# A change to a kernel

A Trainium2 kernel in raw Bass. Each change is traced through the code before it is run; then its result is given, and at the end why.

## The inputs

From the reference program:

~~~python
kernel_name = 'mk_xattn_ffn_d2_seqx_r8_77e9d5'
~~~

The reference program's inputs, by name, type and shape:

~~~text
x: float32 [4, 256, 256]
itok_BxS_13_99985: int32 [4, 256]
ctx_2048: float32 [4, 256, 256]
L0_ffn_weight: bfloat16 [256, 256]
L1_xattn_Wq: float32 [256, 256]
L1_xattn_bq: float32 [256]
L1_xattn_Wkv: float32 [256, 512]
L1_xattn_bkv: float32 [512]
L1_xattn_Wp: float32 [256, 256]
L1_xattn_bp: float32 [256]
L1_ffn_weight: float32 [256, 256]
L1_ffn_bias: float32 [256]
~~~

## The kernel

This version passes the check below. Parts that the changes do not touch are left out, as marked.

~~~python
from contextlib import ExitStack
import concourse.bass as bass
from concourse import mybir
P = 128
F32 = mybir.dt.float32
BF16 = mybir.dt.bfloat16
I16 = mybir.dt.int16
I32 = mybir.dt.int32
ALU = mybir.AluOpType
ACT = mybir.ActivationFunctionType
AX = mybir.AxisListType
EPS = 1e-5
ROUND = 1.5 * 2.0 ** 23
# ... lines 14 to 18 left out
PARTS = 3
def build(nc, x, tok, ctx_in, w8, wq, bq, wkv, bkv, wp, bp, wt, bt, out):
    T = x.shape[0] * x.shape[1]
    D = x.shape[2]
    NT = T // P
    NK = ctx_in.shape[0] * ctx_in.shape[1]
    KT = NK // P
    E = ctx_in.shape[0]
    C = D // P
    H = 16
    HD = D // H
    NP = H // 2
    PER = VOCAB // E
    SCALE = 1.0 / HD ** 0.5
    assert (T, D, NK, E) == (1024, 256, 1024, 4)
    x_v = x.rearrange("b s d -> (b s) d").rearrange("(p t) d -> p t d", t=NT)
    out_v = out.rearrange("b s d -> (b s) d").rearrange("(p t) d -> p t d", t=NT)
    tok_v = tok.rearrange("b s -> (b s)").rearrange("(p t) -> p t", t=NT)
    ctx_v = ctx_in.rearrange("e r d -> (e r) d").rearrange("(r p) d -> p r d", p=P)
    with ExitStack() as st:
        def sb(name, shape, dt=F32):
            return st.enter_context(nc.sbuf_tensor(name, shape, dt))
        def sem(name):
            return st.enter_context(nc.semaphore(name))
        xs = sb("xs", [P, NT, D])
        hs = sb("hs", [P, NT, D])
# ... lines 45 to 50 left out
        wq_s = sb("wq_s", [P, C, D])
        wp_s = sb("wp_s", [P, C, D])
# ... lines 53 to 55 left out
        bq_b = sb("bq_b", [P, D])
        bp_b = sb("bp_b", [P, D])
        bt_b = sb("bt_b", [P, D])
        identf = sb("identf", [P, P])
        identb = sb("identb", [P, P], BF16)
        onesf = sb("onesf", [P, P])
        half = sb("half", [P, NT])
        kv = sb("kv", [P, KT, 2 * D])
        kmax = sb("kmax", [P, KT, H])
        kscale = sb("kscale", [P, KT, H])
        kinv = sb("kinv", [P, KT, H])
# ... lines 67 to 73 stand in the diff
        vdiag = sb("vdiag", [P, C, P])
        vscale = sb("vscale", [P, D])
        vinv = sb("vinv", [P, D])
        vq = sb("vq", [P, KT, D])
# ... lines 78 to 91 left out
        wtT = sb("wtT", [P, C, D])
        stats = sb("stats", [P, NT, 6])
        mv = sb("mv", [P, NT, 2])
        vareps = sb("vareps", [P, NT])
        rstd = sb("rstd", [P, NT])
        nmr = sb("nmr", [P, NT])
        hT = sb("hT", [P, 2, C, P])
# ... lines 99 to 110 left out
        G = 2
        NG = NT // G
        ft = sb("ft", [P, 2, G * D])
        fe = sb("fe", [P, 2, G * D])
# ... lines 115 to 154 stand in the diff
        TRB = [4, 5]
        KVB = [6, 7]
# ... lines 157 to 164 stand in the diff
        idents = sem("idents")
        consts = sem("consts")
        dve_done, act_done, pool_done = sem("dve_done"), sem("act_done"), sem("pool_done")
        ctxT_full, ctxT_d, ctxT_a = sem("ctxT_full"), sem("ctxT_d"), sem("ctxT_a")
        kv_full, kv_ready = sem("kv_full"), sem("kv_ready")
        wide_full, wide_used = sem("wide_full"), sem("wide_used")
        stats_ready, rstd_ready, h_ready = sem("stats_ready"), sem("rstd_ready"), sem("h_ready")
        hT_full, hT_ready = sem("hT_full"), sem("hT_ready")
        z_full, z_sel = sem("z_full"), sem("z_sel")
        sig_ready, gu_ready, guT_full, guT_ready = sem("sig_ready"), sem("gu_ready"), sem("guT_full"), sem("guT_ready")
        y_full, x1_ready = sem("y_full"), sem("x1_ready")
        st2, rstd2, h2_ready = sem("st2"), sem("rstd2"), sem("h2_ready")
        kinv_ready, kn_ready, kround, kd_ready = sem("kinv_ready"), sem("kn_ready"), sem("kround"), sem("kd_ready")
        khi, krest1, kmid, krest2, klo = sem("khi"), sem("krest1"), sem("kmid"), sem("krest2"), sem("klo")
        vmax_ready, vdiag_ready, vinv_ready = sem("vmax_ready"), sem("vdiag_ready"), sem("vinv_ready")
        vn_ready, vals_ready = sem("vn_ready"), sem("vals_ready")
        w_ready = sem("w_ready")
        keysT_full, keysT_ready = sem("keysT_full"), sem("keysT_ready")
        hmax_ready, hinv_ready = sem("hmax_ready"), sem("hinv_ready")
        ft_ready, h8_ready, h8T_full, h8T_ready = sem("ft_ready"), sem("h8_ready"), sem("h8T_full"), sem("h8T_ready")
# ... lines 185 to 197 stand in the diff
        DM = sum(dve_moves(u) for u in range(H))
        AM = H - DM
        def moved(eng, t, u):
            if dve_moves(u):
# ... lines 202 to 223 stand in the diff
            for g in range(2):
                sp.dma_start(ctx[:, 4 * g:4 * g + 4, :], ctx_v[:, 4 * g:4 * g + 4, :]).then_inc(ld_ctx[g], 16)
            sp.dma_start(wkv_s[:, :, :], wkv.rearrange("(c p) n -> p c n", p=P)).then_inc(ld_wkv, 16)
            sp.dma_start(w8_s[:, :, :], w8.rearrange("(c p) n -> p c n", p=P)).then_inc(ld_w8, 16)
            sp.dma_start(wt_s[:, :, :], wt.rearrange("(c p) n -> p c n", p=P)).then_inc(ld_wt, 16)
            sp.dma_start(wq_s[:, :, :], wq.rearrange("(c p) n -> p c n", p=P)).then_inc(ld_wq, 16)
            sp.dma_start(wp_s[:, :, :], wp.rearrange("(c p) n -> p c n", p=P)).then_inc(ld_wp, 16)
            for b_s, b in ((bq_b, bq), (bp_b, bp), (bt_b, bt)):
# ... lines 232 to 238 stand in the diff
            n = [0]
            def step(ins):
                n[0] += 1
                ins.then_inc(pool_done, 1)
                pool.wait_ge(pool_done, n[0])
            g = nc.gpsimd
            g.memset(identf[:, :], 0.0).then_inc(consts, 1)
            g.memset(identb[:, :], 0.0).then_inc(consts, 1)
            g.memset(onesf[:, :], 1.0).then_inc(consts, 1)
            g.memset(half[:, :], -0.5).then_inc(consts, 1)
            pool.wait_ge(consts, 4)
            for m in (identf, identb):
# ... lines 251 to 257 stand in the diff
                step(g.tensor_tensor(nm, mean, rs, ALU.mult))
                g.tensor_scalar(nm, nm, -1.0, None, ALU.mult).then_inc(signal, 1)
            pool.wait_ge(stats_ready, 1)
            inverse_root(mv[:, :, 0], mv[:, :, 1], vareps[:, :], rstd[:, :], nmr[:, :], half[:, :], rstd_ready)
            def keys_and_values(s):
                kk = kv[:, :, 0:D].rearrange("p r (h d) -> p r h d", d=HD)
                def wide(a):
                    return a[:, :, :].unsqueeze(3).broadcast_to([P, KT, H, HD])
                if s == 0:
                    pool.wait_ge(kinv_ready, 1)
                    g.tensor_tensor(kq[:, :, :, :], kk, wide(kinv), ALU.mult).then_inc(kn_ready, 1)
                if s == 1:
                    pool.wait_ge(kround, 1)
                    g.tensor_tensor(krest[:, :, :, :], kq[:, :, :, :], wide(kscale), ALU.mult).then_inc(kd_ready, 1)
                k3 = krest[:, :, :, :].rearrange("p r h d -> p (r h) d")
                if s == 2:
                    pool.wait_ge(khi, 1)
                    g.tensor_tensor(k3, k3, ksplit[:, :, 0, :], ALU.subtract).then_inc(krest1, 1)
                if s == 3:
                    pool.wait_ge(kmid, 1)
                    g.tensor_tensor(k3, k3, ksplit[:, :, 1, :], ALU.subtract).then_inc(krest2, 1)
                if s == 4:
                    pool.wait_ge(vinv_ready, 1)
                    g.tensor_tensor(vq[:, :, :], kv[:, :, D:2 * D],
                                    vinv[:, :].unsqueeze(1).broadcast_to([P, KT, D]), ALU.mult).then_inc(vn_ready, 1)
            for s in range(NT):
                if s < 5:
                    keys_and_values(s)
# ... lines 286 to 339 stand in the diff
            act.dma_start(xs[:, :, :], x_v).then_inc(ld_x, 16)
            act.dma_start(tokens[:, :], tok_v).then_inc(ld_tok, 16)
            act.dma_start(bkv_b[:, :], bkv.partition_broadcast(P)).then_inc(ld_bkv, 16)
            for g in range(2):
                act.wait_ge(ctxT_full, 2 * g + 2)
                a.copy(ctxT[:, 1, 512 * g:512 * g + 512], ps[:, 2 * g + 1, :]).then_inc(ctxT_a, 1)
            act.wait_ge(rstd_ready, 1)
            for t in range(NT):
                a.activation(hs[:, t, :], xs[:, t, :], ACT.Identity, bias=nmr[:, t:t + 1],
                             scale=rstd[:, t:t + 1]).then_inc(h_ready, 1)
            def copy_hT(t):
# ... lines 351 to 353 left out
                a.copy(hT[:, t % 2, :, :], ps[:, TRB[0], 0:D].rearrange("p (c q) -> p c q", c=C)).then_inc(hT_ready, 1)
            def copy_guT(t):
# ... lines 356 to 358 left out
                a.copy(guT[:, t % 2, :, :], ps[:, TRB[1], 0:D].rearrange("p (c q) -> p c q", c=C)).then_inc(guT_ready, 1)
            def second_norm(t):
                act.wait_ge(rstd2, t + 1)
                a.activation(hs[:, t, :], xs[:, t, :], ACT.Identity, bias=nmr[:, t:t + 1],
                             scale=rstd[:, t:t + 1]).then_inc(h2_ready, 1)
            def key_parts(s):
                k3 = krest[:, :, :, :].rearrange("p r h d -> p (r h) d")
                for i, (need, done) in enumerate(((kd_ready, khi), (krest1, kmid), (krest2, klo))):
                    if s == 3 + i:
                        act.wait_ge(need, 1)
                        a.copy(ksplit[:, :, i, :], k3).then_inc(done, 1)
            copy_hT(0)
            for s in range(NT + 1):
# ... lines 372 to 379 left out
                    a.activation(sig[:, s % 2, :], zsel[:, s % 2, :], ACT.Sigmoid).then_inc(sig_ready, 1)
                if s >= 2:
# ... lines 382 to 390 stand in the diff
                    act.wait_ge(h8_ready, g - 1)
                a.activation(ft[:, g % 2, :], hs[:, G * g:G * g + G, :].rearrange("p t d -> p (t d)"), ACT.Copy,
                             scale=hinv[:, 0:1]).then_inc(ft_ready, 1)
            scale_ft(0)
            for g in range(NG):
                if g + 1 < NG:
                    scale_ft(g + 1)
                act.wait_ge(h8T_full, g + 1)
                a.copy(h8T[:, g % 2, :, :].rearrange("p c q -> p (c q)"),
                       ps[:, 6 + g % 2, :].bitcast(BF16)[:, 0:G * D]).then_inc(h8T_ready, 1)
                act.wait_ge(o8_full, g + 1)
# ... lines 402 to 430 stand in the diff
                    act.wait_ge(t_full, i + 1)
                    if i >= 2:
# ... lines 433 to 440 stand in the diff
                    if u >= 1:
# ... lines 442 to 458 stand in the diff
            n = [0]
            def step(ins):
                n[0] += 1
                ins.then_inc(dve_done, 1)
                dve.wait_ge(dve_done, n[0])
            dve.wait_ge(ld_x, 16)
            for t in range(NT):
                last = v.bn_stats(stats[:, t, :], xs[:, t, :])
# ... lines 467 to 484 left out
            for r in range(KT):
                dve.wait_ge(kv_full, r + 1)
                v.tensor_tensor(kv[:, r, :], ps[:, KVB[r % 2], :], bkv_b[:, :], ALU.add).then_inc(kv_ready, 1)
# ... lines 488 to 504 left out
            def background(s):
                if s == 0:
                    v.tensor_reduce(vmax[:, :], kv[:, :, D:2 * D].rearrange("p r c -> p c r"), AX.X, ALU.max,
                                    apply_absolute_value=True).then_inc(vmax_ready, 1)
                    dve.wait_ge(ld_w8, 16)
                    v.tensor_reduce(wamax[:, :], w8_s[:, :, :], AX.XY, ALU.max,
                                    apply_absolute_value=True).then_inc(w_ready, 1)
# ... lines 512 to 522 left out
                if s == 2:
                    wide_wait()
                    wide_free(v.tensor_copy(vscale[:, :], ps[:, 7, 0:D]))
                    v.reciprocal(vinv[:, :], vscale[:, :]).then_inc(vinv_ready, 1)
                if s == 3:
                    wide_wait()
                    wide_free(v.tensor_reduce(w1[:, 0:1], ps[0:1, 7, 0:P], AX.X, ALU.max))
                    v.tensor_scalar(w1[:, 1:2], w1[:, 0:1], 1.0 / E4M3_MAX, 1e-12, ALU.mult, ALU.max).then_inc(w_ready, 1)
# ... lines 531 to 536 left out
                if s == 5:
# ... lines 538 to 541 left out
                    v.tensor_scalar(vals[:, :, :], vq[:, :, :], ROUND, ROUND, ALU.add, ALU.subtract).then_inc(vals_ready, 1)
                if s == 6:
                    dve.wait_ge(ld_wt, 16)
                    step(v.tensor_reduce(thr[:, :], wt_s[:, :, :], AX.X, ALU.add, apply_absolute_value=True))
                    v.tensor_scalar(nthr[:, :], thr[:, :], 1.0 / D, -0.7, ALU.mult, ALU.mult)
                    step(v.tensor_scalar(thr[:, :], thr[:, :], 1.0 / D, 0.7, ALU.mult, ALU.mult))
                    for c in range(C):
                        last = v.tensor_scalar(wlow[:, c, :], wt_s[:, c, :], nthr[:, c:c + 1], None, ALU.is_lt)
                    step(last)
                    for c in range(C):
# ... lines 552 to 557 stand in the diff
            def largest_h(t):
                dve.wait_ge(h2_ready, t + 1)
                v.tensor_reduce(hmax[:, t:t + 1], hs[:, t, :], AX.X, ALU.max,
                                apply_absolute_value=True).then_inc(hmax_ready, 1)
            def add_experts(t):
                dve.wait_ge(y_full, t + 1)
                for e in range(E):
                    step(v.scalar_tensor_tensor(xs[:, t, :], Y[:, e, :], mask[:, e, t:t + 1], xs[:, t, :],
                                                ALU.mult, ALU.add))
                step(v.bn_stats(stats[:, t, :], xs[:, t, :]))
                v.bn_aggr(mv[:, t, :], stats[:, t, :]).then_inc(st2, 1)
            for s in range(NT + 1):
                if s < NT:
# ... lines 571 to 573 left out
                    for e in range(1, E):
                        ins = v.scalar_tensor_tensor(zs, Z[:, e, :], mask[:, e, s:s + 1], zs, ALU.mult, ALU.add)
# ... lines 576 to 579 left out
                    v.tensor_tensor(zz[:, s % 2, :], zs, zs, ALU.mult).then_inc(dve_done, 1)
# ... lines 581 to 585 left out
                    v.tensor_tensor(gu[:, s % 2, :], zz[:, s % 2, :], sig[:, s % 2, :], ALU.mult).then_inc(gu_ready, 1)
# ... lines 587 to 589 left out
                    largest_h(s - 3)
                if s < NT:
# ... lines 592 to 597 stand in the diff
            wide_free(v.tensor_reduce(h1[:, 0:1], ps[0:1, 7, 0:P], AX.X, ALU.max))
            v.tensor_scalar(h1[:, 1:2], h1[:, 0:1], 1.0 / E4M3_MAX, 1e-12, ALU.mult, ALU.max).then_inc(hmax_ready, 1)
            wide_wait()
            wide_free(v.tensor_copy(hscale[:, :], ps[:, 7, 0:1]))
            v.tensor_tensor(sab[:, :], hscale[:, :], w8scale[:, :], ALU.mult)
            v.reciprocal(hinv[:, :], hscale[:, :]).then_inc(hinv_ready, 1)
            def add_o8(g):
                dve.wait_ge(o8_ready, g + 1)
                xg = xs[:, G * g:G * g + G, :].rearrange("p t d -> p (t d)")
                v.tensor_tensor(xg, xg, o8[:, g % 2, :], ALU.add).then_inc(x2_ready, 1)
            for g in range(NG):
                dve.wait_ge(ft_ready, g + 1)
                if g >= 2:
                    dve.wait_ge(h8T_full, g - 1)
                fp8_round(ft[:, g % 2, :], fe[:, g % 2, :], h8[:, g % 2, :], h8_ready)
# ... lines 613 to 645 stand in the diff
                if i >= 4:
                    dve.wait_ge(bias_ready, i - 3)
                v.tensor_reduce(nmax[:, u % 4:u % 4 + 1],
                                     ps[:, 2 * (i % NS):2 * (i % NS) + 2, :].rearrange("p a n -> p (a n)"),
                                     AX.X, ALU.max, negate=True).then_inc(max_ready, 1)
            def head_move(t, u):
                if dve_moves(u):
                    i = t * H + u
                    dve.wait_ge(t_full, i + 1)
                    if i >= 2:
# ... lines 656 to 692 stand in the diff
                    if u >= 2:
# ... lines 694 to 719 stand in the diff
            pe.wait_ge(idents, 2)
            for g in range(2):
                pe.wait_ge(ld_ctx[g], 16)
                for c in range(C):
                    for r in range(4):
                        last = m.transpose(ps[:, 2 * g + c, r * P:(r + 1) * P], ctx[:, 4 * g + r, c * P:(c + 1) * P],
                                           identf[:, :])
# ... lines 727 to 812 left out
            pe.wait_ge(consts, 6)
            pe.wait_ge(guT_ready, NT)
            k4 = ksplit[:, :, :, :].rearrange("p (r j a) s d -> p r j (a s d)", r=KT, a=2)
# ... lines 816 to 821 stand in the diff
            pe.wait_ge(hmax_ready, NT + 1)
            pe.wait_ge(wide_used, 6)
            m.transpose(ps[0:1, 7, 0:P], hmax1[:, 0:1], identf[:, :]).then_inc(wide_full, 1)
            pe.wait_ge(hmax_ready, NT + 2)
            m.matmul(ps[:, 7, 0:1], onesf[0:1, :], h1[:, 1:2], start=True, stop=True).then_inc(wide_full, 1)
            pe.wait_ge(wide_used, 8)
            for g in range(NG):
# ... lines 829 to 832 left out
                for c in range(G * C):
                    last = m.transpose(h8t[:, c * P:(c + 1) * P], h8[:, g % 2, c * P:(c + 1) * P], identb[:, :])
                last.then_inc(h8T_full, 1)
                pe.wait_ge(h8T_ready, g + 1)
                if g >= 2:
                    pe.wait_ge(o8_ready, g - 1)
                for i in range(G):
                    for c in range(C):
# ... lines 841 to 881 stand in the diff
                i = t * H + u
                pe.wait_ge(exp_done, i + 1)
                if i >= 1:
                    moved(pe, *divmod(i - 1, H))
                for k in range(KT):
                    last = m.transpose(T_all[:, k * P:(k + 1) * P], prob[:, u % 2, k * P:(k + 1) * P].bitcast(BF16), identb[:, :])
# ... lines 888 to 909 stand in the diff
                for u in range(H):
                    turn(t, u)
                    if u + NS < H:
                        scores(t, u + NS)
                    elif t + 1 < NT:
                        scores(t + 1, u + NS - H)
                    if u >= 1:
# ... lines 917 to 934 stand in the diff
    import numpy as np
    import concourse.bacc as bacc
# ... lines 937 to 939 left out
    for name in _NAMES:
        a = np.ascontiguousarray(inputs[name])
        arrays[f"in_{name}"] = a
        args.append(nc.dram_tensor(f"in_{name}", a.shape, mybir.dt.from_np(a.dtype), kind="ExternalInput").ap())
# ... lines 944 to 948 left out
~~~

## The check

Each version is built for the chip and then run in the instruction-level simulator with its race detector on. The run must end, and the outputs must be finite and agree with the reference within bounds. A version can fail by a data race, a semaphore race, a deadlock, NaN or inf, wrong values, a read of memory that it has not written, or a refusal by the build. The simulator fills memory that was never written with NaN and refuses most reads of bytes that still belong to an earlier tile. The race detector takes semaphore waits and drains, with what follows from them, as order. Queue order serves between TensorE's matmuls and transposes, except in the row-tile case below; on another engine it does not order a compute instruction's write after an earlier compute instruction's read, whatever the distance. It also counts as data races, when nothing orders them, two engines on one PSUM bank and 32-partition quadrant, reads included; two matmuls from different row tiles of one tiling mode into one bank and quadrant; and two Pool instructions in which different Q7 cores both read or both write the same 16 partitions, the cores being counted from each operand's start partition. A wait on an engine's compute instruction covers its earlier compute instructions. Most reads of SBUF or PSUM bytes last written under another tensor's name are refused, padding included.

## Change 1, to the kernel above

~~~diff
--- before.py
+++ after.py
@@ -67,7 +67,7 @@
         kq = sb("kq", [P, KT, H, HD])
         krest = sb("krest", [P, KT, H, HD])
         ksplit = sb("ksplit", [P, KT * H, 4, HD], BF16)
-        keysT = sb("keysT", [P, NP, NK], BF16)
+        keysT = sb("keysT", [P, H, NK], BF16)
         vmax = sb("vmax", [P, D])
         vmaxT = sb("vmaxT", [P, C])
         vscT = sb("vscT", [P, C])
@@ -115,40 +115,24 @@
         h8 = sb("h8", [P, 2, G * D], BF16)
         h8T = sb("h8T", [P, 2, G * C, P], BF16)
         o8 = sb("o8", [P, 2, G * D], BF16)
-        pst = sb("pst", [P, 6])
-        pmv = sb("pmv", [P, 2])
-        pve = sb("pve", [P, 1])
-        prs = sb("prs", [P, 1])
-        pnm = sb("pnm", [P, 1])
-        h3 = sb("h3", [P, D])
-        h3T = sb("h3T", [P, C, P])
-        qraw = sb("qraw", [P, D])
-        qmax = sb("qmax", [P, H])
-        qscale = sb("qscale", [P, 2, H])
-        qinv = sb("qinv", [P, H])
-        qn = sb("qn", [P, D])
-        qsplit = sb("qsplit", [P, H, 4, HD], BF16)
-        qT = sb("qT", [P, NP, P], BF16)
+        qraw = kq
+        qmax = sb("qmax", [P, NT, H])
+        qscale = sb("qscale", [P, NT, H])
+        qinv = sb("qinv", [P, NT, H])
+        qint = ksplit[:, :, :, :].rearrange("p (t h) s d -> p t h (s d)", h=H)
+        qT = kv[:, :, :].bitcast(BF16).rearrange("p t (j q) -> p t j q", q=P)
         nmax = sb("nmax", [P, 4])
         ebias = sb("ebias", [P, 4])
+        qcur = sb("qcur", [P, H])
         prob = sb("prob", [P, 2, NK], I16)
         probT = sb("probT", [P, 2, KT, P], BF16)
-        lsum = sb("lsum", [P, H])
+        lsum = sb("lsum", [P, NT, H])
         linv = sb("linv", [P, H])
-        att0 = sb("att0", [P, D])
-        att = sb("att", [P, D])
-        attT = sb("attT", [P, C, P])
-        x3b = sb("x3b", [P, D])
-        x3 = sb("x3", [P, D])
-        ost = sb("ost", [P, 6])
-        omv = sb("omv", [P, 2])
-        ove = sb("ove", [P, 1])
-        ors = sb("ors", [P, 1])
-        onm = sb("onm", [P, 1])
-        h4 = sb("h4", [P, D])
-        h4T = sb("h4T", [P, C, P])
-        x4b = sb("x4b", [P, D])
-        x4 = sb("x4", [P, D])
+        att = krest[:, :, :, :].rearrange("p t h d -> p t (h d)")
+        attT = sb("attT", [P, 2, C, P])
+        h4 = sb("h4", [P, 2, D])
+        x4b = sb("x4b", [P, 2, D])
+        x4 = vq
         ps = st.enter_context(nc.psum_tensor("ps", [P, 8, 512], F32))
         Z = ps[:, 0:2, :].rearrange("p a (e d) -> p (a e) d", d=D)
         Y = ps[:, 2:4, :].rearrange("p a (e d) -> p (a e) d", d=D)
@@ -157,8 +141,6 @@
         NS = 3
         T_all = ps[:, 6, :].bitcast(BF16)
         PV = ps[:, 7, 0:D]
-        MISC = ps[:, 7, D:2 * D]
-        MISCB = MISC.bitcast(BF16)
         ld_ctx = [sem("ld_ctx0"), sem("ld_ctx1")]
         ld_x, ld_tok, ld_wkv, ld_bkv = sem("ld_x"), sem("ld_tok"), sem("ld_wkv"), sem("ld_bkv")
         ld_w8, ld_wt, ld_wq, ld_wp, ld_b = sem("ld_w8"), sem("ld_wt"), sem("ld_wq"), sem("ld_wp"), sem("ld_b")
@@ -185,13 +167,14 @@
         o8_full, o8_ready, x2_ready = sem("o8_full"), sem("o8_ready"), sem("x2_ready")
         s_full, bias_ready, exp_done = sem("s_full"), sem("bias_ready"), sem("exp_done")
         t_full, t_used_d, t_used_a, pv_done = sem("t_full"), sem("t_used_d"), sem("t_used_a"), sem("pv_done")
-        q_stats, h3_ready, qraw_ready, qn_ready, q_ready = (
-            sem("q_stats"), sem("h3_ready"), sem("qraw_ready"), sem("qn_ready"), sem("q_ready"))
-        misc_full, misc_used = sem("misc_full"), sem("misc_used")
-        att0_ready, att_ready, x3_ready, h4_ready, x4_ready = (
-            sem("att0_ready"), sem("att_ready"), sem("x3_ready"), sem("h4_ready"), sem("x4_ready"))
-        x3b_ready, x4b_ready = sem("x3b_ready"), sem("x4b_ready")
-        linv_ready, max_ready = sem("linv_ready"), sem("max_ready")
+        st3, rstd3, h3_ready = sem("st3"), sem("rstd3"), sem("h3_ready")
+        h3T_full, h3T_ready, q_full, qraw_ready = sem("h3T_full"), sem("h3T_ready"), sem("q_full"), sem("qraw_ready")
+        qinv_ready, qn_ready, qint_ready = sem("qinv_ready"), sem("qn_ready"), sem("qint_ready")
+        qT_full, qT_a, qT_d, qcur_ready = sem("qT_full"), sem("qT_a"), sem("qT_d"), sem("qcur_ready")
+        att_ready, attT_full, attT_ready, proj_full = sem("att_ready"), sem("attT_full"), sem("attT_ready"), sem("proj_full")
+        st4, rstd4, h4_ready, h4T_full, h4T_ready = sem("st4"), sem("rstd4"), sem("h4_ready"), sem("h4T_full"), sem("h4T_ready")
+        tern_full, x3b_ready, x4b_ready, x4_ready = sem("tern_full"), sem("x3b_ready"), sem("x4b_ready"), sem("x4_ready")
+        max_ready, keysT2, scaled_wp = sem("max_ready"), sem("keysT2"), sem("scaled_wp")
         stored = sem("stored")
         def dve_moves(u):
             return u % 8 in (0, 2, 4, 6, 7)
@@ -202,22 +185,6 @@
                 eng.wait_ge(t_used_d, t * DM + sum(dve_moves(i) for i in range(u + 1)))
             else:
                 eng.wait_ge(t_used_a, t * AM + sum(not dve_moves(i) for i in range(u + 1)))
-        MISC_PER = 8
-        def misc_no(kind, t):
-            order = {"q2": 1, "attT": 2, "proj": 3, "h4T": 4, "tern": 5, "h3T": 6, "q": 7, "q1": 8}
-            if kind in ("h3T", "q", "q1"):
-                t = t - 1
-            if kind in ("attT", "proj", "h4T", "tern"):
-                t = t + 1
-            k = order[kind]
-            if t == -1:
-                return k - 5
-            if t == 0:
-                return 3 + (1 if k == 1 else k - 4)
-            if t == NT:
-                return 3 + 4 + 8 * (NT - 2) + 5 + k - 1
-            return 3 + 4 + 8 * (t - 1) + k
-        AT = {"q2": 1, "attT": 3, "proj": 4, "h4T": 6, "tern": 7, "h3T": 8, "q": 9, "q1": 12}
         block = st.enter_context(nc.Block())
         @block.sync
         def _(sp):
@@ -232,7 +199,7 @@
                 sp.dma_start(b_s[:, :], b.partition_broadcast(P)).then_inc(ld_b, 16)
             for t in range(NT):
                 sp.wait_ge(x4_ready, t + 1)
-                sp.dma_start(out_v[:, t, :], x4[:, :]).then_inc(stored, 16)
+                sp.dma_start(out_v[:, t, :], x4[:, t, :]).then_inc(stored, 16)
             sp.wait_ge(stored, 16 * NT)
         @block.gpsimd
         def _(pool):
@@ -251,7 +218,7 @@
                 g.affine_select(out=m[:, :], in_=m[:, :], compare_op=ALU.not_equal, fill=1.0, base=0,
                                 pattern=[[-1, P]], channel_multiplier=1).then_inc(idents, 1)
             g.memset(ksplit[:, :, PARTS, :], 0.0).then_inc(consts, 1)
-            g.memset(qsplit[:, :, PARTS, :], 0.0).then_inc(consts, 1)
+            g.memset(keysT[:, :, :].bitcast(F32), 0.0).then_inc(consts, 1)
             def inverse_root(mean, var, ve, rs, nm, h, signal):
                 step(g.tensor_scalar(ve, var, EPS, None, ALU.add))
                 step(g.tensor_tensor(rs, ve, h, ALU.pow))
@@ -286,54 +253,36 @@
                 pool.wait_ge(st2, s + 1)
                 inverse_root(mv[:, s, 0:1], mv[:, s, 1:2], vareps[:, s:s + 1], rstd[:, s:s + 1],
                              nmr[:, s:s + 1], half[:, 0:1], rstd2)
-            def prepare(t):
-                pool.wait_ge(q_stats, t + 1)
-                inverse_root_h(pmv, pve, prs, pnm)
-                g.tensor_scalar(h3[:, :], xs[:, t, :], prs[:, 0:1], pnm[:, 0:1], ALU.mult, ALU.add).then_inc(h3_ready, 1)
-            def inverse_root_h(m, ve, rs, nm):
-                step(g.tensor_scalar(ve[:, :], m[:, 1:2], EPS, None, ALU.add))
-                step(g.tensor_tensor(rs[:, :], ve[:, :], half[:, 0:1], ALU.pow))
-                step(g.tensor_tensor(nm[:, :], m[:, 0:1], rs[:, :], ALU.mult))
-                step(g.tensor_scalar(nm[:, :], nm[:, :], -1.0, None, ALU.mult))
-            def prepare_q(t):
-                pool.wait_ge(qraw_ready, t + 1)
-                g.tensor_tensor(qn[:, :].rearrange("p (h d) -> p h d", d=HD),
-                                qraw[:, :].rearrange("p (h d) -> p h d", d=HD),
-                                qinv[:, :].unsqueeze(2).broadcast_to([P, H, HD]), ALU.mult).then_inc(qn_ready, 1)
-            def finish(t):
-                if t >= 1:
-                    pool.wait_ge(x3_ready, t)
-                g.tensor_tensor(x3b[:, :], xs[:, t, :], bp_b[:, :], ALU.add).then_inc(x3b_ready, 1)
-                pool.wait_ge(att0_ready, t + 1)
-                g.tensor_tensor(att[:, :], att0[:, :], vscale[:, :], ALU.mult).then_inc(att_ready, 1)
-            def finish_norm(t):
-                pool.wait_ge(x3_ready, t + 1)
-                inverse_root_h(omv, ove, ors, onm)
-                step(g.tensor_scalar(h4[:, :], x3[:, :], ors[:, 0:1], onm[:, 0:1], ALU.mult, ALU.add))
-                g.tensor_tensor(x4b[:, :], x3[:, :], bt_b[:, :], ALU.add).then_inc(h4_ready, 1)
+            def norm(t, need, signal):
+                pool.wait_ge(need, t + 1)
+                inverse_root(mv[:, t, 0:1], mv[:, t, 1:2], vareps[:, t:t + 1], rstd[:, t:t + 1],
+                             nmr[:, t:t + 1], half[:, 0:1], signal)
+            for t in range(NT):
+                norm(t, st3, rstd3)
+            pool.wait_ge(qinv_ready, 1)
+            g.tensor_tensor(qraw[:, NT // 2:, :, :], qraw[:, NT // 2:, :, :],
+                            qinv[:, NT // 2:, :].unsqueeze(3).broadcast_to([P, NT // 2, H, HD]),
+                            ALU.mult).then_inc(qn_ready, 1)
             def exp_bias(t, u):
                 i = t * H + u
                 pool.wait_ge(max_ready, i + 1)
                 if i >= 4:
                     pool.wait_ge(exp_done, i - 3)
-                g.tensor_scalar(ebias[:, u % 4:u % 4 + 1], nmax[:, u % 4:u % 4 + 1], qscale[:, t % 2, u:u + 1],
+                g.tensor_scalar(ebias[:, u % 4:u % 4 + 1], nmax[:, u % 4:u % 4 + 1], qcur[:, u:u + 1],
                                 LN255, ALU.mult, ALU.add).then_inc(bias_ready, 1)
-            pool.wait_ge(ld_b, 48)
-            prepare(0)
-            prepare_q(0)
-            for t in range(NT):
+            for t in range(NT):
+                step(g.tensor_copy(qcur[:, :], qscale[:, t, :]))
                 for u in range(H):
                     exp_bias(t, u)
-                    if t >= 1 and u == 1:
-                        finish(t - 1)
-                    if t >= 1 and u == AT["proj"] + 1:
-                        finish_norm(t - 1)
-                    if t < NT - 1 and u == 6:
-                        prepare(t + 1)
-                    if t < NT - 1 and u == AT["q"] + 1:
-                        prepare_q(t + 1)
-            finish(NT - 1)
-            finish_norm(NT - 1)
+            pool.wait_ge(ld_b, 48)
+            for t in range(NT):
+                step(g.tensor_tensor(xs[:, t, :], xs[:, t, :], bp_b[:, :], ALU.add))
+            pool.sem_inc(x3b_ready, 1)
+            for t in range(NT):
+                norm(t, st4, rstd4)
+                if t >= 2:
+                    pool.wait_ge(x4_ready, t - 1)
+                g.tensor_tensor(x4b[:, t % 2, :], xs[:, t, :], bt_b[:, :], ALU.add).then_inc(x4b_ready, 1)
         @block.scalar
         def _(act):
             a = nc.scalar
@@ -382,9 +331,10 @@
                     second_norm(s - 2)
                 key_parts(s)
             second_norm(NT - 1)
+            act.wait_ge(consts, 6)
             for j in range(NP):
                 act.wait_ge(keysT_full, j + 1)
-                a.copy(keysT[:, j, :], ps[:, 4 + j % 2, :].bitcast(BF16)).then_inc(keysT_ready, 1)
+                a.copy(keysT[0:64, 2 * j, :], ps[0:64, 4 + j % 2, :].bitcast(BF16)).then_inc(keysT_ready, 1)
             act.wait_ge(hinv_ready, 1)
             def scale_ft(g):
                 if g >= 2:
@@ -402,29 +352,29 @@
                 if g >= 2:
                     act.wait_ge(x2_ready, g - 1)
                 a.activation(o8[:, g % 2, :], ps[:, g % 2, :], ACT.Copy, scale=sab[:, 0:1]).then_inc(o8_ready, 1)
-            def copy_misc(kind, t, dst, src):
-                act.wait_ge(misc_full, misc_no(kind, t))
-                a.copy(dst, src).then_inc(misc_used, 1)
-            def from_misc(kind, t):
-                if kind == "h3T":
-                    copy_misc(kind, t, h3T[:, :, :].rearrange("p c q -> p (c q)"), MISC)
-                if kind == "attT":
-                    copy_misc(kind, t, attT[:, :, :].rearrange("p c q -> p (c q)"), MISC)
-                if kind == "h4T":
-                    copy_misc(kind, t, h4T[:, :, :].rearrange("p c q -> p (c q)"), MISC)
-                if kind in ("q1", "q2"):
-                    lo = 0 if kind == "q1" else NP // 2
-                    copy_misc(kind, t, qT[:, lo:lo + NP // 2, :].rearrange("p j q -> p (j q)"), MISCB)
+            def third_norm(t):
+                act.wait_ge(rstd3, t + 1)
+                a.activation(hs[:, t, :], xs[:, t, :], ACT.Identity, bias=nmr[:, t:t + 1],
+                             scale=rstd[:, t:t + 1]).then_inc(h3_ready, 1)
+            third_norm(0)
+            for t in range(NT):
+                if t + 1 < NT:
+                    third_norm(t + 1)
+                act.wait_ge(h3T_full, t + 1)
+                if t >= 2:
+                    act.wait_ge(q_full, t - 1)
+                a.copy(hT[:, t % 2, :, :].rearrange("p c q -> p (c q)"), ps[:, t % 2, 0:D]).then_inc(h3T_ready, 1)
+            for t in range(0, NT, 2):
+                act.wait_ge(qT_full, t + 1)
+                a.copy(qT[:, t, :, :].rearrange("p j q -> p (j q)"), ps[:, t, :].bitcast(BF16)).then_inc(qT_a, 1)
             def head_exp(t, u):
                 act.wait_ge(bias_ready, t * H + u + 1)
                 i = t * H + u
                 if i >= 2:
                     act.wait_ge(t_full, i - 1)
-                if t >= 1 and u == 0:
-                    act.wait_ge(linv_ready, t)
                 a.activation(prob[:, u % 2, :], ps[:, 2 * (i % NS):2 * (i % NS) + 2, :].rearrange("p a n -> p (a n)"),
-                             ACT.Exp, bias=ebias[:, u % 4:u % 4 + 1], scale=qscale[:, t % 2, u:u + 1],
-                             accum_out=lsum[:, u:u + 1]).then_inc(exp_done, 1)
+                             ACT.Exp, bias=ebias[:, u % 4:u % 4 + 1], scale=qscale[:, t, u:u + 1],
+                             accum_out=lsum[:, t, u:u + 1]).then_inc(exp_done, 1)
             def head_move(t, u):
                 if not dve_moves(u):
                     i = t * H + u
@@ -433,8 +383,6 @@
                         act.wait_ge(pv_done, i - 1)
                     a.copy(probT[:, u % 2, :, :].rearrange("p k q -> p (k q)"),
                            T_all.bitcast(I16)).then_inc(t_used_a, 1)
-            from_misc("h3T", 0)
-            from_misc("q1", 0)
             for t in range(NT):
                 for u in range(H):
                     head_exp(t, u)
@@ -442,17 +390,31 @@
                         head_move(t, u - 1)
                     elif t >= 1:
                         head_move(t - 1, H - 1)
-                    for kind, at in AT.items():
-                        if at == u:
-                            if kind == "q2":
-                                from_misc(kind, t)
-                            elif kind in ("attT", "h4T") and t >= 1:
-                                from_misc(kind, t - 1)
-                            elif kind in ("h3T", "q1") and t < NT - 1:
-                                from_misc(kind, t + 1)
             head_move(NT - 1, H - 1)
-            from_misc("attT", NT - 1)
-            from_misc("h4T", NT - 1)
+            def copy_attT(t):
+                act.wait_ge(attT_full, t + 1)
+                if t >= 2:
+                    act.wait_ge(proj_full, t - 1)
+                a.copy(attT[:, t % 2, :, :].rearrange("p c q -> p (c q)"), ps[:, t % 2, 0:D]).then_inc(attT_ready, 1)
+            def fourth_norm(t):
+                act.wait_ge(rstd4, t + 1)
+                if t >= 2:
+                    act.wait_ge(h4T_full, t - 1)
+                a.activation(h4[:, t % 2, :], xs[:, t, :], ACT.Identity, bias=nmr[:, t:t + 1],
+                             scale=rstd[:, t:t + 1]).then_inc(h4_ready, 1)
+            def copy_h4T(t):
+                act.wait_ge(h4T_full, t + 1)
+                if t >= 2:
+                    act.wait_ge(tern_full, t - 1)
+                a.copy(hT[:, t % 2, :, :].rearrange("p c q -> p (c q)"), ps[:, 4 + t % 2, 0:D]).then_inc(h4T_ready, 1)
+            copy_attT(0)
+            for t in range(NT + 1):
+                if t + 1 < NT:
+                    copy_attT(t + 1)
+                if t < NT:
+                    fourth_norm(t)
+                if t >= 1:
+                    copy_h4T(t - 1)
         @block.vector
         def _(dve):
             v = nc.vector
@@ -552,6 +514,11 @@
                         last = v.scalar_tensor_tensor(wtern[:, c, :], wt_s[:, c, :], thr[:, c:c + 1], wlow[:, c, :],
                                                       ALU.is_gt, ALU.subtract)
                     last.then_inc(w_ready, 1)
+                if s == 6:
+                    dve.wait_ge(ld_wp, 16)
+                    for c in range(C):
+                        last = v.tensor_scalar(wp_s[:, c, :], wp_s[:, c, :], vscT[:, c:c + 1], None, ALU.mult)
+                    last.then_inc(scaled_wp, 1)
                 if s == 7:
                     wide_wait()
                     wide_free(v.tensor_copy(wtT[:, :, :].rearrange("p c n -> p (c n)"), ps[:, 7, :]))
@@ -592,6 +559,10 @@
                     background(s)
             largest_h(NT - 2)
             largest_h(NT - 1)
+            dve.wait_ge(consts, 6)
+            for j in range(NP):
+                dve.wait_ge(keysT_full, j + 1)
+                v.tensor_copy(keysT[64:128, 2 * j + 1, :], ps[64:128, 4 + j % 2, :].bitcast(BF16)).then_inc(keysT2, 1)
             dve.wait_ge(hmax_ready, NT)
             v.tensor_reduce(hmax1[:, :], hmax[:, :], AX.X, ALU.max).then_inc(hmax_ready, 1)
             wide_wait()
@@ -613,33 +584,40 @@
                 if g >= 1:
                     add_o8(g - 1)
             add_o8(NG - 1)
-            def q_norm(t):
-                if t >= 1:
-                    dve.wait_ge(h3_ready, t)
-                else:
-                    dve.wait_ge(x2_ready, NG)
-                step(v.bn_stats(pst[:, :], xs[:, t, :]))
-                v.bn_aggr(pmv[:, :], pst[:, :]).then_inc(q_stats, 1)
-            def q_quant(t):
-                dve.wait_ge(misc_full, misc_no("q", t))
-                if t >= 1:
-                    dve.wait_ge(qn_ready, t)
-                v.tensor_tensor(qraw[:, :], MISC, bq_b[:, :], ALU.add).then_inc(misc_used, 1)
-                dve.wait_ge(misc_used, misc_no("q", t))
-                step(v.tensor_reduce(qmax[:, :], qraw[:, :].rearrange("p (h d) -> p h d", d=HD), AX.X, ALU.max,
-                                     apply_absolute_value=True))
-                step(v.tensor_scalar(qmax[:, :], qmax[:, :], SCALE / 127.0, 1e-8, ALU.mult, ALU.max))
-                v.tensor_copy(qscale[:, t % 2, :], qmax[:, :])
-                step(v.reciprocal(qinv[:, :], qmax[:, :]))
-                v.tensor_scalar(qinv[:, :], qinv[:, :], SCALE, None, ALU.mult).then_inc(qraw_ready, 1)
-            def q_round(t):
-                dve.wait_ge(qn_ready, t + 1)
-                if t >= 1:
-                    dve.wait_ge(misc_full, misc_no("q2", t - 1))
-                qv = qn[:, :].rearrange("p (h d) -> p h d", d=HD)
-                step(v.tensor_scalar(qv, qv, ROUND, ROUND, ALU.add, ALU.subtract))
-                v.tensor_copy(qsplit[:, :, 0:PARTS, :],
-                              qv.unsqueeze(2).broadcast_to([P, H, PARTS, HD])).then_inc(q_ready, 1)
+            def q_stats(t):
+                step(v.bn_stats(stats[:, t, :], xs[:, t, :]))
+                v.bn_aggr(mv[:, t, :], stats[:, t, :]).then_inc(st3, 1)
+            dve.wait_ge(ld_b, 48)
+            dve.wait_ge(x2_ready, NG)
+            q_stats(0)
+            q_stats(1)
+            for t in range(NT):
+                if t + 2 < NT:
+                    q_stats(t + 2)
+                dve.wait_ge(q_full, t + 1)
+                v.tensor_tensor(qraw[:, t, :, :].rearrange("p h d -> p (h d)"), ps[:, 2 + t % 2, 0:D], bq_b[:, :],
+                                ALU.add).then_inc(qraw_ready, 1)
+            dve.wait_ge(qraw_ready, NT)
+            step(v.tensor_reduce(qmax[:, :, :], qraw[:, :, :, :], AX.X, ALU.max, apply_absolute_value=True))
+            step(v.tensor_scalar(qscale[:, :, :], qmax[:, :, :], SCALE / 127.0, 1e-8, ALU.mult, ALU.max))
+            step(v.reciprocal(qinv[:, :, :], qscale[:, :, :]))
+            v.tensor_scalar(qinv[:, :, :], qinv[:, :, :], SCALE, None, ALU.mult).then_inc(qinv_ready, 1)
+            dve.wait_ge(qinv_ready, 1)
+            h2 = NT // 2
+            step(v.tensor_tensor(qraw[:, 0:h2, :, :], qraw[:, 0:h2, :, :],
+                                 qinv[:, 0:h2, :].unsqueeze(3).broadcast_to([P, h2, H, HD]), ALU.mult))
+            for half_no in range(2):
+                if half_no == 1:
+                    dve.wait_ge(qn_ready, 1)
+                part = slice(half_no * h2, (half_no + 1) * h2)
+                for i in range(PARTS):
+                    last = v.tensor_scalar(ksplit[:, half_no * h2 * H:(half_no + 1) * h2 * H, i, :],
+                                           qraw[:, part, :, :].rearrange("p t h d -> p (t h) d"), ROUND, ROUND,
+                                           ALU.add, ALU.subtract)
+                last.then_inc(qint_ready, 1)
+            for t in range(1, NT, 2):
+                dve.wait_ge(qT_full, t + 1)
+                v.tensor_copy(qT[:, t, :, :].rearrange("p j q -> p (j q)"), ps[:, t, :].bitcast(BF16)).then_inc(qT_d, 1)
             def head_max(t, u):
                 i = t * H + u
                 dve.wait_ge(s_full, i + 1)
@@ -656,37 +634,13 @@
                         dve.wait_ge(pv_done, i - 1)
                     v.tensor_copy(probT[:, u % 2, :, :].rearrange("p k q -> p (k q)"),
                                   T_all.bitcast(I16)).then_inc(t_used_d, 1)
-            def invert_sums(t):
+            def divide(t):
                 dve.wait_ge(exp_done, (t + 1) * H)
-                v.reciprocal(linv[:, :], lsum[:, :]).then_inc(linv_ready, 1)
-            def divide(t):
-                dve.wait_ge(linv_ready, t + 1)
+                step(v.reciprocal(linv[:, :], lsum[:, t, :]))
                 dve.wait_ge(pv_done, (t + 1) * H)
-                if t >= 1:
-                    dve.wait_ge(att_ready, t)
-                v.tensor_tensor(att0[:, :].rearrange("p (h d) -> p h d", d=HD),
+                v.tensor_tensor(att[:, t, :].rearrange("p (h d) -> p h d", d=HD),
                                 PV.rearrange("p (h d) -> p h d", d=HD),
-                                linv[:, :].unsqueeze(2).broadcast_to([P, H, HD]), ALU.mult).then_inc(att0_ready, 1)
-            def add_proj(t):
-                dve.wait_ge(misc_full, misc_no("proj", t))
-                dve.wait_ge(x3b_ready, t + 1)
-                if t >= 1:
-                    dve.wait_ge(h4_ready, t)
-                v.tensor_tensor(x3[:, :], MISC, x3b[:, :], ALU.add).then_inc(misc_used, 1)
-                dve.wait_ge(misc_used, misc_no("proj", t))
-                step(v.bn_stats(ost[:, :], x3[:, :]))
-                v.bn_aggr(omv[:, :], ost[:, :]).then_inc(x3_ready, 1)
-            def add_tern(t):
-                dve.wait_ge(misc_full, misc_no("tern", t))
-                dve.wait_ge(h4_ready, t + 1)
-                if t >= 1:
-                    dve.wait_ge(stored, 16 * t)
-                v.tensor_tensor(x4[:, :], MISC, x4b[:, :], ALU.add).then_inc(misc_used, 1)
-                dve.wait_ge(misc_used, misc_no("tern", t))
-                v.sem_inc(x4_ready, 1)
-            q_norm(0)
-            q_quant(0)
-            q_round(0)
+                                linv[:, :].unsqueeze(2).broadcast_to([P, H, HD]), ALU.mult).then_inc(att_ready, 1)
             for t in range(NT):
                 for u in range(H):
                     head_max(t, u)
@@ -694,26 +648,26 @@
                         head_move(t, u - 2)
                     elif t >= 1:
                         head_move(t - 1, H - 2 + u)
-                    if u == 0 and t >= 1:
-                        invert_sums(t - 1)
                     if u == 1 and t >= 1:
                         divide(t - 1)
-                    if u == AT["proj"] + 1 and t >= 1:
-                        add_proj(t - 1)
-                    if u == AT["tern"] + 1 and t >= 1:
-                        add_tern(t - 1)
-                    if u == 6 and t < NT - 1:
-                        q_norm(t + 1)
-                    if u == AT["q"] + 1 and t < NT - 1:
-                        q_quant(t + 1)
-                    if u == AT["q"] + 2 and t < NT - 1:
-                        q_round(t + 1)
             head_move(NT - 1, H - 2)
             head_move(NT - 1, H - 1)
-            invert_sums(NT - 1)
             divide(NT - 1)
-            add_proj(NT - 1)
-            add_tern(NT - 1)
+            def add_proj(t):
+                dve.wait_ge(proj_full, t + 1)
+                dve.wait_ge(x3b_ready, 1)
+                step(v.tensor_tensor(xs[:, t, :], ps[:, 2 + t % 2, 0:D], xs[:, t, :], ALU.add))
+                step(v.bn_stats(stats[:, t, :], xs[:, t, :]))
+                v.bn_aggr(mv[:, t, :], stats[:, t, :]).then_inc(st4, 1)
+            def add_tern(t):
+                dve.wait_ge(tern_full, t + 1)
+                dve.wait_ge(x4b_ready, t + 1)
+                v.tensor_tensor(x4[:, t, :], ps[:, 6 + t % 2, 0:D], x4b[:, t % 2, :], ALU.add).then_inc(x4_ready, 1)
+            for t in range(NT + 1):
+                if t < NT:
+                    add_proj(t)
+                if t >= 1:
+                    add_tern(t - 1)
         @block.tensor
         def _(pe):
             m = nc.tensor
@@ -816,6 +770,7 @@
             for j in range(NP):
                 if j >= 2:
                     pe.wait_ge(keysT_ready, j - 1)
+                    pe.wait_ge(keysT2, j - 1)
                 for r in range(KT):
                     last = m.transpose(ps[:, 4 + j % 2, :].bitcast(BF16)[:, r * P:(r + 1) * P], k4[:, r, j, :], identb[:, :])
                 last.then_inc(keysT_full, 1)
@@ -841,41 +796,42 @@
                         last = m.matmul(ps[:, g % 2, i * D:(i + 1) * D], h8T[:, g % 2, i * C + c, :], w8T[:, c, :],
                                         start=(c == 0), stop=(c == C - 1))
                 last.then_inc(o8_full, 1)
-            pending = [0]
-            def into_misc(kind, t):
-                k = misc_no(kind, t)
-                if k >= 2:
-                    pe.wait_ge(misc_used, k - 1)
-                if kind in ("h3T", "attT", "h4T"):
-                    src, need = {"h3T": (h3, h3_ready), "attT": (att, att_ready), "h4T": (h4, h4_ready)}[kind]
-                    pe.wait_ge(need, t + 1)
-                    for c in range(C):
-                        last = m.transpose(MISC[:, c * P:(c + 1) * P], src[:, c * P:(c + 1) * P], identf[:, :])
-                elif kind in ("q", "proj", "tern"):
-                    src, w = {"q": (h3T, wq_s), "proj": (attT, wp_s), "tern": (h4T, wtT)}[kind]
-                    for c in range(C):
-                        last = m.matmul(MISC, src[:, c, :], w[:, c, :], start=(c == 0), stop=(c == C - 1))
-                else:
-                    pe.wait_ge(q_ready, t + 1)
-                    lo = 0 if kind == "q1" else NP // 2
-                    for j in range(NP // 2):
-                        last = m.transpose(MISCB[:, j * P:(j + 1) * P],
-                                           qsplit[:, 2 * (lo + j):2 * (lo + j) + 2, :, :].rearrange("p a s d -> p (a s d)"),
-                                           identb[:, :])
-                last.then_inc(misc_full, 1)
-                pending[0] = k
+            pe.wait_ge(ld_wq, 16)
+            pe.wait_ge(keysT_ready, NP)
+            pe.wait_ge(keysT2, NP)
+            pe.wait_ge(o8_ready, NG)
+            def norm_T(t, src, bank, need, full):
+                pe.wait_ge(need, t + 1)
+                for c in range(C):
+                    last = m.transpose(ps[:, bank, c * P:(c + 1) * P], src[:, c * P:(c + 1) * P], identf[:, :])
+                last.then_inc(full, 1)
+            def product(t, lhs, w, bank, need, full):
+                pe.wait_ge(need, t + 1)
+                for c in range(C):
+                    last = m.matmul(ps[:, bank, 0:D], lhs[:, c, :], w[:, c, :], start=(c == 0), stop=(c == C - 1))
+                last.then_inc(full, 1)
+            norm_T(0, hs[:, 0, :], 0, h3_ready, h3T_full)
+            for t in range(NT):
+                if t + 1 < NT:
+                    if t >= 1:
+                        pe.wait_ge(h3T_ready, t)
+                    norm_T(t + 1, hs[:, t + 1, :], (t + 1) % 2, h3_ready, h3T_full)
+                if t >= 2:
+                    pe.wait_ge(qraw_ready, t - 1)
+                product(t, hT[:, t % 2, :, :], wq_s, 2 + t % 2, h3T_ready, q_full)
+            pe.wait_ge(qraw_ready, NT)
+            for t in range(NT):
+                pe.wait_ge(qint_ready, 1 + t // (NT // 2))
+                for j in range(NP):
+                    last = m.transpose(ps[:, t, :].bitcast(BF16)[:, j * P:(j + 1) * P],
+                                       qint[:, t, 2 * j:2 * j + 2, :].rearrange("p a x -> p (a x)"), identb[:, :])
+                last.then_inc(qT_full, 1)
             def scores(t, u):
                 i = t * H + u
                 if i >= NS:
                     pe.wait_ge(exp_done, i - NS + 1)
-                if u == 0:
-                    pe.wait_ge(misc_used, misc_no("q1", t))
-                if u == H // 2:
-                    pe.wait_ge(misc_used, misc_no("q2", t))
-                lo = 64 * (u % 2)
-                rows = slice(lo, lo + PARTS * HD)
                 for b in range(2):
-                    last = m.matmul(ps[:, 2 * (i % NS) + b, :], qT[rows, u // 2, :], keysT[rows, u // 2, 512 * b:512 * b + 512],
+                    last = m.matmul(ps[:, 2 * (i % NS) + b, :], qT[:, t, u // 2, :], keysT[:, u, 512 * b:512 * b + 512],
                                     start=True, stop=True)
                 last.then_inc(s_full, 1)
             def turn(t, u):
@@ -888,22 +844,15 @@
                 last.then_inc(t_full, 1)
             def weigh(t, u):
                 moved(pe, t, u)
-                pe.wait_ge(misc_used, pending[0])
                 if u == 0 and t >= 1:
-                    pe.wait_ge(att0_ready, t)
+                    pe.wait_ge(att_ready, t)
                 for k in range(KT):
                     last = m.matmul(PV[:, u * HD:(u + 1) * HD], probT[:, u % 2, k, :], vals[:, k, u * HD:(u + 1) * HD],
                                     start=(k == 0), stop=(k == KT - 1))
                 last.then_inc(pv_done, 1)
-            pe.wait_ge(ld_wq, 16)
-            pe.wait_ge(ld_wp, 16)
             pe.wait_ge(vals_ready, 1)
-            pe.wait_ge(keysT_ready, NP)
-            pe.wait_ge(o8_ready, NG)
-            pe.wait_ge(wide_used, 8)
-            into_misc("h3T", 0)
-            into_misc("q", 0)
-            into_misc("q1", 0)
+            pe.wait_ge(qT_a, NT // 2)
+            pe.wait_ge(qT_d, NT // 2)
             for u in range(NS):
                 scores(0, u)
             for t in range(NT):
@@ -917,18 +866,25 @@
                         weigh(t, u - 1)
                     elif t >= 1:
                         weigh(t - 1, H - 1)
-                    for kind, at in AT.items():
-                        if at == u:
-                            if kind == "q2":
-                                into_misc(kind, t)
-                            elif kind in ("attT", "proj", "h4T", "tern"):
-                                if t >= 1:
-                                    into_misc(kind, t - 1)
-                            elif t < NT - 1:
-                                into_misc(kind, t + 1)
             weigh(NT - 1, H - 1)
-            for kind in ("attT", "proj", "h4T", "tern"):
-                into_misc(kind, NT - 1)
+            pe.wait_ge(scaled_wp, 1)
+            norm_T(0, att[:, 0, :], 0, att_ready, attT_full)
+            for t in range(NT + 1):
+                if t < NT:
+                    if t + 1 < NT:
+                        if t >= 1:
+                            pe.wait_ge(attT_ready, t)
+                        norm_T(t + 1, att[:, t + 1, :], (t + 1) % 2, att_ready, attT_full)
+                    if t >= 2:
+                        pe.wait_ge(st4, t - 1)
+                    product(t, attT[:, t % 2, :, :], wp_s, 2 + t % 2, attT_ready, proj_full)
+                if t >= 1:
+                    if t >= 3:
+                        pe.wait_ge(h4T_ready, t - 2)
+                    norm_T(t - 1, h4[:, (t - 1) % 2, :], 4 + (t - 1) % 2, h4_ready, h4T_full)
+                    if t >= 3:
+                        pe.wait_ge(x4_ready, t - 2)
+                    product(t - 1, hT[:, (t - 1) % 2, :, :], wtT, 6 + (t - 1) % 2, h4T_ready, tern_full)
 _NAMES = ["x", "itok_BxS_13_99985", "ctx_2048", "L0_ffn_weight", "L1_xattn_Wq", "L1_xattn_bq", "L1_xattn_Wkv",
           "L1_xattn_bkv", "L1_xattn_Wp", "L1_xattn_bp", "L1_ffn_weight", "L1_ffn_bias"]
 def kernel(**inputs):
~~~

### Trace

1. Hunks in order.
- `keysT` doubles to [P, 16, 1024] bf16.
- Buffers: `qraw = kq`, `qint` on `ksplit`, `qT` on `kv`, `att` on `krest`, `x4 = vq`; new `qcur`; per-tile `qscale`, `qinv`, `lsum`; two-slot `attT`, `h4`, `x4b`.
- `MISC` removed; semaphores replaced; `misc_no`, `AT` removed.
- Store reads `x4[:, t, :]`.
- Pool: memset of `keysT`; `norm`, second half of `qraw`, `qcur` copy per tile, tail.
- ScalarE: `keysT[0:64, 2j]`; `third_norm`, `hT` and even `qT` copies; tail.
- VectorE: `wp_s` scaled; `keysT[64:128, 2j+1]`; q phase; `divide`; tail.
- TensorE: `keysT2` wait; q phase over banks 0 to 7; full-height `scores`; tail.

2. Space. `keysT` adds 16384 bytes per partition, the removed buffers return about 14 KiB, and other growth is under 5 KiB. Several allocations are left out, so the total cannot be formed.

3. `keysT`. `consts` still counts four memsets plus two, matching the unchanged `pe.wait_ge(consts, 6)`. Both copying engines wait `consts >= 6` before writing. Do the two readers collide in bank `4 + j % 2`? ScalarE reads partitions 0 to 63 and VectorE 64 to 127. The Trainium skill, PSUM — Partial Sum Buffer, states that engines on different quadrants of one bank run clean. Refill at j=2 (bank 4) waits `keysT_ready >= 1` and `keysT2 >= 1`; at j=7 (bank 5) both `>= 6`, the copies of j=5. The unwritten half of each head holds the memset's zeros, so in `scores` the other head's 64 rows of `qT` contribute nothing.

4. `wp_s` scaling. It follows `ld_wp >= 16` and the `step` waits of `s == 6`, which cover earlier VectorE work. The lines that write `vscT` are left out. TensorE waits `scaled_wp >= 1` before the projection.

5. Third norm. `q_stats` follows `dve.wait_ge(x2_ready, NG)`, which covers the `xs` adds and earlier reads of `stats`. Does `third_norm` overwrite `hs` under `scale_ft`? The chain `rstd3` ← `st3` ← `x2_ready >= 4` ← `o8_ready >= 4` passes through a ScalarE instruction later than every `scale_ft` and `second_norm`. That also orders Pool's rewrite of `rstd` and `nmr`. Banks 0 and 1 are freed by `pe.wait_ge(o8_ready, NG)`. At t=1, `norm_T(2)` refills bank 0 after `h3T_ready >= 1`; at t=2 the copy into `hT` slot 0 waits `q_full >= 1` and the product into bank 2 waits `qraw_ready >= 1`; at t=7 `qraw_ready >= 6` frees bank 3.

6. Aliases. VectorE writes `kq` and `ksplit` after `q_full`, raised by TensorE after `keysT_ready >= 8`, which lies behind the key transposes and Pool's read of `kq`. Slot `PARTS` of `ksplit` keeps its zeros. Pool scales `qraw[:, 4:]` after `qinv_ready`, and VectorE rounds that half after `qn_ready >= 1`. The transposes into bank t follow `qraw_ready >= 8` (banks 2, 3), `h3T_ready >= 8` in the last product (0, 1), the key waits (4, 5), and `h8T_ready` with `wide_used >= 8` (6, 7). `qT` is 1024 bf16 per t, one bank; Pool's reads of `kv` precede `rstd3`. `scores` starts after `qT_a >= 4` and `qT_d >= 4`, so all banks are drained.

7. `qcur`, first trip. `step(g.tensor_copy(qcur[:, :], qscale[:, t, :]))` at t=0 follows `pool.wait_ge(qinv_ready, 1)`, which covers the write of `qscale`. The `step` wait orders the copy before `exp_bias(0, 0)`.

8. `qcur`, second trip. `exp_bias(0, u)` reads `qcur[:, u:u + 1]` as a pointer scalar and raises `bias_ready`. The copy for t=1 rewrites all 16 columns. Which waits has Pool made by then?
- `step` places its wait on `pool_done` after the copy, and the previous `pool_done` wait came before u=0.
- Pool never waits on `bias_ready`; `qcur_ready` is declared and appears in no printed wait.
- At i=15, `exp_done >= 12` means the exp of i=11 has finished; it waited `bias_ready >= 12`, which covers the biases of u=0 to 11.
- At i=15, `max_ready >= 16`: `head_max` for i=15 waited `bias_ready >= 12`, again u up to 11. Its `s_full >= 16` rests on `exp_done >= 13` in `scores`, which covers u=12, and on `turn(0, 12)`, the same exp.
- The reads of columns 13, 14 and 15 are covered by no wait. For u=15 none is possible, since that instruction is the copy's direct neighbour with nothing between them.

The check does not take queue order for a compute instruction's write after an earlier compute instruction's read off TensorE. The Trainium skill, GPSIMD Engine Reference, also states that an instruction's completion gates only what waits on its semaphore and does not hold back the next Pool instruction. The old code read `qscale[:, t % 2, ...]`, rewritten by VectorE half a tile later; the new single slot has no such distance. The pair is unordered at t=1 and again at t=2 through 7: a data race in SBUF.

9. Rest of the head loop. `lsum[:, t, u]` is written once, so the removed `linv_ready` wait guards nothing now. `weigh(t, 0)` waits `att_ready >= t` before rewriting bank 7, which `MISC` no longer shares. The rewrite of `linv` follows `s_full` values raised after that wait, so the previous multiply has finished.

10. Tail. Pool's `xs += bp_b` follows `max_ready`, behind every third-norm read; `sem_inc(x3b_ready, 1)` follows the last `step` wait. Bank 0 is free because `turn` waited `exp_done >= 128`. Is there a cycle at t=1? TensorE's `tern(0)` needs `h4T_ready >= 1`; ScalarE first runs `fourth_norm(1)`, needing `rstd4 >= 2` ← `st4 >= 2` ← `proj_full >= 2`, which TensorE has already raised. At t=2, `add_proj(2)` follows `add_tern(0)`, whose `x4b_ready >= 1` Pool raised at t=0. `x4b` slot 0 at t=2 waits `x4_ready >= 1`. Each store has its own slice of `vq`, and `stored` is now read only at its full 128.

11. Weighing. Steps 3 to 7 close on printed waits, and the tail shows no cycle. The space total and the writer of `vscT` are not printed and carry no finding. The fault of step 8 has no closing wait on any schedule and is met at the start of tile 1, before any tail code runs. The forecast is a data race on `qcur` between `exp_bias(0, 15)` and the copy for t=1.

Verdict before the run: it fails with a data race (chance of passing: 5 in 100).

### Result

The version failed with a data race.

~~~text
RaceCondition: Single-core race (core 0)
WRITE(qcur) without proper synchronization with prior op READ(qcur) which is Pool instruction #102, but this WRITE is only synchronized with Pool instructions through #101.
Prior Instruction I-281 :  PL TensorScalarPtr wait:S[exp_done]>=10 out=[dt.float32@ebias_set+1:[[4, 128], [1, 1]]] in=[dt.float32@nmax_set+1:[[4, 128], [1, 1]], dt.float32@qcur_set+13:[[16, 128], [1, 1]], 5.541263545158426] op0=AluOpType.mult reverse0=False op1=AluOpType.add reverse1=False apply_transpose=False is_tensor_scalar_addr=False is_scalar_tensor_tensor=False is_tensor_tensor_scan=False negate_second_output=False  update:S[bias_ready]++1
Current Instruction I-288 :  PL TensorCopy out=[dt.float32@qcur_set:[[16, 128], [1, 16]]] in=[dt.float32@qscale_set+16:[[128, 128], [1, 16]]]  update:S[pool_done]++1
~~~

## Trying a fix

Step 8 found this: I-281 (`qcur_set+13`, `exp_done` >= 10) is `exp_bias(0, 13)`, Pool #102; I-288 is tile 1's copy, covered through #101, column 12. Before each later copy Pool must wait for `bias_ready` to reach 16t, ordering columns 13 to 15 as well.

~~~diff
--- before.py
+++ after.py
@@ -272,4 +272,6 @@
                                 LN255, ALU.mult, ALU.add).then_inc(bias_ready, 1)
             for t in range(NT):
+                if t >= 1:
+                    pool.wait_ge(bias_ready, t * H)
                 step(g.tensor_copy(qcur[:, :], qscale[:, t, :]))
                 for u in range(H):
~~~

At tile t Pool has already issued exactly 16t increments of `bias_ready`, so the wait covers every read of the old `qcur` and depends on no later instruction; later increments follow it in Pool's program. No memory or count changes. Tile 1 onward and the tail have not yet been exercised, and the writer of `vscT` is left out, so a hidden second fault or wrong values remain the main risk. Chance of passing: 86 in 100.

The patched version passed the check.

The run confirms the missing order; the patched version was not run on a chip. The patch cures the fault: the copy now starts only after all sixteen reads of the previous tile are complete. It gives up any overlap of that copy with the last biases. Another place to mend is `exp_bias`, which could read `qscale[:, t, u:u + 1]` directly, as `head_exp` does; that was not run.

## Why change 1 failed

The rule is the check's, borne out by the message: off TensorE, queue order does not order a compute instruction's write after an earlier compute instruction's read. Before the change Pool read two-slot `qscale`, whose rewrite by VectorE stood behind `dve.wait_ge(bias_ready, i - 3)`.

Harm on a chip is unsettled. The hazard that the Trainium skill, GPSIMD Engine Reference, reports as measured is a read of partitions another core wrote; here each core reads and rewrites its own.

The trace in hindsight. Step 8 decided it: its count of covered reads agrees with the message. Step 11's forecast named the pair at u=15; the message reported the first uncovered read instead.

Two remarks in step 8 need care. "For u=15 none is possible" holds only of the code as traced: a wait can be put between the two neighbours, as the patched version does. "Half a tile later" is loose, since a slot last read at u=15 was rewritten at u=10 of the next tile, 11 heads later, and what protected it was the `bias_ready` wait in `head_max`, not distance.

Step 2 could not form the space total, and step 4 rested on the left-out writer of `vscT`. The version built, which settles the space. The patched version passed with only the wait added, which settles `vscT` and the aliases for the check.

To carry over. When an engine other than TensorE rewrites bytes that it has itself read, find for each earlier read the semaphore wait or drain before the rewrite that covers it, directly or through other engines. A wait placed after the write orders none of those reads before it.
